# Gated cross-attention with running-max decay, then a SwiGLU and GELU feed-forward

A Trainium2 kernel in raw Bass, and a series of changes to it. Each change is traced through the code, then its result is given.

The kernel works on eight pairs of batch rows and keeps three pairs in flight: `batch(i, ...)` runs the feed-forward of pair `i`, the attention of `j = i + 1` and the gates of `g = i + 2`. The PE issues the products, ACT the table functions and copies, DVE the scans, norms and `lo` remainders; SP, with some help from ACT and Pool, moves data. From pair 2 on, `gates` writes strips in PSUM, `take_gate_strips` copies them out, `sort_gates` reorders them through DRAM into `gates_in`, and `soft_cap` and `softplus` turn them into `rows` and `f_row`. DVE then runs `scan_f`, `shift_g` and `scan_m` over those rows. All order across engines comes from cumulative semaphores, such as `s_gact` with three steps a pair, `s_scan` with six, and `s_lo` and `s_hi` with sixteen.

## The inputs

The reference program's inputs, by name, type and shape:

~~~text
x: float32 [16, 256, 256]
ctx_1024: float32 [16, 256, 256]
L0_xattn_ifgate_w: float32 [16, 768]
L0_xattn_ifgate_b: float32 [16]
L0_xattn_outnorm_w: float32 [256]
L0_ffn_w1_w: float32 [1024, 256]
L0_ffn_w1_s: float32 [1024]
L0_ffn_w2_w: float32 [1024, 256]
L0_ffn_w2_s: float32 [1024]
L0_ffn_h1_w: float32 [1024, 1024]
L0_ffn_h1_s: float32 [1024]
L0_ffn_h2_w: float32 [1024, 1024]
L0_ffn_h2_s: float32 [1024]
L0_ffn_w3_w: float32 [256, 1024]
L0_ffn_w3_s: float32 [256]
~~~

## The kernel

This version passes the check below. Parts that the changes do not touch are left out, as marked.

~~~python
from contextlib import ExitStack
import numpy as np
import concourse.bass as bass
from concourse import mybir
ALU = mybir.AluOpType
ACT = mybir.ActivationFunctionType
AX = mybir.AxisListType
F32 = mybir.dt.float32
F32R = mybir.dt.float32r
BF16 = mybir.dt.bfloat16
I32 = mybir.dt.int32
P = 128
BATCH, SEQ, DIM = 16, 256, 256
HEADS, DH = 8, 32
HID = 1024
TILES = SEQ // P
CH = DIM // P
KH = HID // P
ROWGRP = P // DH
DV = DH + 1
STRIP = 32
STRIPS = P // STRIP
CAP = 15.0
SCORE_SCALE = float(1.0 / np.sqrt(DH))
BACKEND_EPS, RMS_EPS, LN_EPS = 5e-05, 1e-06, 1e-05
MASKED = 1e30
RSQRT_SEED = 0x5F3759DF
W = 2
PAIRS = BATCH // W
NT = W * SEQ
Q = W * TILES
BH = W * HEADS
UNIT = 1024
# ... lines 34 to 38 left out
UNITS = UNIT_W3 + KH * DIM // UNIT
COLS = UNITS * UNIT
LOADS = ((0, 2), (0, 2), (1, 2), (1, 2), (1, 1), (1, 3), (2, 4), (2, 4), (3, 2))
LAYERS = 4
GELU = 4
STAGE = 4
RAW = 4
ROW_G, ROW_FLOOR, ROW_CHUNK = 0, 32, 64
ROWS = ROW_CHUNK + BH
GATE_COLS = ROW_FLOOR + BH
COMPARED_BEFORE_LAST = 6
RSQRT_STEPS = 11
NORM_STEPS = 3 + RSQRT_STEPS
MIX_STEPS = 8 + RSQRT_STEPS + 1
GATE_STEPS = 3
SCAN_STEPS = 6
RESIDUAL_STEPS = 3
MASK_STEPS = W * CH
EXP_STEPS = W * CH
SMAT_STEPS = W * ROWGRP
def build(nc, x, x_t, ctx_tok, ctx_t, gate_w, gate_b, outnorm_w, w_cols, scales, w3_s, out):
    with ExitStack() as stack:
        def sb(name, shape, dt=F32):
            return stack.enter_context(nc.sbuf_tensor(name, shape, dt))
        def sem(name):
            return stack.enter_context(nc.semaphore(name))
        x1_kept = nc.dram_tensor("x1_kept", [PAIRS, P, Q, DIM], F32, kind="Internal").ap()
        m_rows = nc.dram_tensor("m_rows", [BH, SEQ], F32, kind="Internal").ap()
        gate_rows = nc.dram_tensor("gate_rows", [P, P], F32, kind="Internal").ap()
        moment_rows = nc.dram_tensor("moment_rows", [2, P, Q], F32, kind="Internal").ap()
# ... lines 69 to 100 left out
        gw = sb("gw", [P, 2 * CH, STRIP])
        gates_in = sb("gates_in", [GATE_COLS, SEQ])
        scl = sb("scl", [P, 4, KH])
        gb_in = sb("gb_in", [GATE_COLS, 1])
# ... lines 105 to 116 left out
        ps_f = stack.enter_context(nc.psum_tensor("ps_f", [P, 4, NT], F32))
        ps_a = stack.enter_context(nc.psum_tensor("ps_a", [P, 4, NT], F32))
# ... lines 119 to 147 left out
        s_root = sem("s_root")
        s_z_first = sem("s_z_first")
        s_zT_first = sem("s_zT_first")
        s_zTe_first = sem("s_zTe_first")
        s_near_first = sem("s_near_first")
        s_z2_first = sem("s_z2_first")
        s_z2T_first = sem("s_z2T_first")
        s_z2hi_first = sem("s_z2hi_first")
        s_z2lo_first = sem("s_z2lo_first")
        s_gb = sem("s_gb")
        s_ident = sem("s_ident")
        s_wgt = [sem(f"s_wgt{n}") for n in range(LAYERS)]
        s_raw = [sem(f"s_raw{n}") for n in range(RAW)]
        s_inexact = sem("s_inexact")
        s_inexact_sum = sem("s_inexact_sum")
        s_inexact_all = sem("s_inexact_all")
        s_general = sem("s_general")
        s_unit = [sem(f"s_unit{n}") for n in range(STAGE)]
        s_x1in = sem("s_x1in")
        s_zin = sem("s_zin")
        s_xin = [sem(f"s_xin{n}") for n in range(2)]
        s_ctxT = [sem(f"s_ctxT{n}") for n in range(2)]
        s_v = sem("s_v")
        s_norm1 = sem("s_norm1")
        s_moments = sem("s_moments")
        s_moments_out = sem("s_moments_out")
        s_moments_in = sem("s_moments_in")
        s_xT = sem("s_xT")
        s_xT_centred = sem("s_xT_centred")
        s_z = sem("s_z")
        s_zT = sem("s_zT")
        s_zTe = sem("s_zTe")
        s_gate = sem("s_gate")
        s_gate_strips = sem("s_gate_strips")
        s_gate_out = sem("s_gate_out")
        s_gate_in = sem("s_gate_in")
        s_gates_clear = sem("s_gates_clear")
        s_gact = sem("s_gact")
        s_scan = sem("s_scan")
        s_mst = sem("s_mst")
        s_mall = [sem(f"s_mall{n}") for n in range(W)]
        s_colT = sem("s_colT")
        s_cols = sem("s_cols")
        s_ecols = sem("s_ecols")
        s_floor = sem("s_floor")
        s_mask = sem("s_mask")
        s_exp = sem("s_exp")
        s_qk = sem("s_qk")
        s_smat = sem("s_smat")
        s_kwt = sem("s_kwt")
        s_st = sem("s_st")
        s_state = sem("s_state")
        s_pv = sem("s_pv")
        s_farmm = sem("s_farmm")
        s_far = sem("s_far")
        s_near = sem("s_near")
        s_num = sem("s_num")
        s_mix = sem("s_mix")
        s_resid = sem("s_resid")
        s_x1kept = sem("s_x1kept")
        s_norm2 = sem("s_norm2")
        s_z2 = sem("s_z2")
        s_z2T = sem("s_z2T")
        s_z2hi = sem("s_z2hi")
        s_z2lo = sem("s_z2lo")
        s_a = sem("s_a")
        s_ab = sem("s_ab")
        s_silu = sem("s_silu")
        s_hf = sem("s_hf")
        s_hi1 = sem("s_hi1")
        s_lo1 = sem("s_lo1")
        s_mm = sem("s_mm")
        s_gelu = sem("s_gelu")
# ... lines 221 to 229 left out
        def first(j):
            return isinstance(j, int) and j == 0
        def zT(j):
            return work[:, 0:CH] if first(j) else zT_buf[:]
        def ctxT(j):
            return work[:, CH:2 * CH] if first(j) else ctxT_buf[:]
        def moment_spread(k):
            per_token = z[:].rearrange("p q d -> p (q d)").rearrange("p (k t q) -> p k q t", k=2, q=Q)[:, k]
            return per_token.rearrange("p (o q) t -> p o q t", o=1).to_broadcast([P, CH, Q, P])
        def by_tile(a):
            return a.rearrange("p c (q t) -> p c q t", q=Q)
        def plain(j):
            return j < W
# ... lines 243 to 248 left out
        FIRST_WEIGHED = (2, 3, 0, 1)
# ... lines 250 to 252 left out
        CENTRED = (2, 3)
        def gate_of(j):
            return ps_a[:, 3, 0:SEQ] if isinstance(j, int) and j == 1 else gate_out
        def x1_first(q):
            return ps_f[:, q, 0:DIM]
        def x_landed(j):
            return s_xin[j % 2], 16 * (j // 2 + j % 2)
        def spread_out(h):
            return ps_f[:, h // 2, h % 2 * SEQ:(h % 2 + 1) * SEQ]
        def score_out(j, b, rowgrp):
            return ps_f[:, rowgrp] if first(j) and b else ps_a[:, rowgrp]
        def value_out(j, b, t):
            if first(j):
                return (ps_f if b else ps_a)[:, 2 + t, 0:HEADS * DV]
            return ps_a[:, 2 + b, 0:HEADS * DV]
        def resident(i):
            return xs[i % 2] if isinstance(i, int) else xs[0]
        def turn_of(i):
            return 2 * i % 4 if isinstance(i, int) else 0
        def reuse(eng, semaphore, value):
            if not (isinstance(value, int) and value <= 0):
                eng.wait_ge(semaphore, value)
        def score_tiles(b):
            return decay[:, b * HEADS * SEQ:(b + 1) * HEADS * SEQ].rearrange("p (c r n) -> p c r n", c=CH, r=ROWGRP)
        def decay_of(b, h, t):
            at = ((b * HEADS + h) * TILES + t) * P
            return decay[:, at:at + P]
        ORDER = [u for n in range(N_W1) for u in (UNIT_W1 + n, UNIT_W2 + n)] + list(range(UNIT_H1, UNITS))
        PER_SLOT = [len(range(n, UNITS, STAGE)) for n in range(STAGE)]
        def weights_in(eng, layer):
            eng.wait_ge(s_wgt[layer], 16 * sum(n == layer for n, _ in LOADS))
        def unit_landed(i, u):
            q = ORDER.index(u)
            return s_unit[q % STAGE], 16 * (PER_SLOT[q % STAGE] * i + q // STAGE + 1)
        def load_general(eng):
            eng.wait_ge(s_general, 1)
            return eng.value_load(general[0:1, 0:1])
        def if_general(eng, path, flag=None):
            with eng.If((load_general(eng) if flag is None else flag) != 0):
                with eng.Fori(0, PAIRS) as i:
                    path(i)
        block = stack.enter_context(nc.Block())
        def raw(n):
            return decay[:, n % RAW * UNIT:(n % RAW + 1) * UNIT]
        def marks(n):
            return z[:].rearrange("p q d -> p (q d)")[:, n % 2 * UNIT // 2:(n % 2 + 1) * UNIT // 2].bitcast(BF16)
        @block.sync
        def _(sp):
            def load_z(j):
                if j > W:
                    sp.wait_ge(s_zTe, j)
                else:
                    sp.wait_ge(s_zT, j)
                sp.dma_start(z[:], x[j]).then_inc(s_zin, 16)
            def spread_moments(j):
                sp.wait_ge(s_moments, j - W + 1)
                reuse(sp, s_moments_in, 16 * (j - W))
                sp.dma_start(moment_rows.rearrange("k p q -> p k q"), moments[:]).then_inc(s_moments_out, 16)
                sp.wait_ge(s_moments_out, 16 * (j - W) + 16)
                sp.dma_start(z[:].rearrange("p q d -> p (q d)"),
                             moment_rows.rearrange("(o k) p q -> o (k p q)", o=1).to_broadcast([P, 2 * NT])).then_inc(s_moments_in, 16)
            def load_xT(j):
                sp.wait_ge(s_farmm, j)
                sp.dma_start(zT(j), x_t[j]).then_inc(s_xT, 16)
            def load_ctxT(j):
                reuse(sp, s_qk, W * j if j > 1 else 0)
                sp.dma_start(ctxT(j), ctx_t[j]).then_inc(s_ctxT[j % 2], 16)
            def load_v(j):
                reuse(sp, s_pv, Q * j)
                reuse(sp, s_kwt, j)
                sp.dma_start(v_aug[:], ctx_tok[j]).then_inc(s_v, 16)
            def load_x(j):
                reuse(sp, s_out, 16 * (j - 1))
                sp.dma_start(xs[j % 2][:], x[j]).then_inc(s_xin[j % 2], 16)
            def sort_gates(j):
                sp.wait_ge(s_gate_strips, j - W + 1)
                reuse(sp, s_gate_in, 16 * W * 2 * (j - W))
                sp.dma_start(gate_rows, gate_strips).then_inc(s_gate_out, 16)
                sp.wait_ge(s_gate_out, 16 * (j - W) + 16)
                if j == W:
                    sp.wait_ge(s_gates_clear, 1)
                else:
                    sp.wait_ge(s_gact, GATE_STEPS * (j - 1) + 1)
                by_head = gate_rows.rearrange("(b t y) n -> b y t n", b=W, t=TILES)
                for k, r0 in enumerate((ROW_G, ROW_FLOOR)):
                    for b in range(W):
                        at = slice(r0 + b * HEADS, r0 + (b + 1) * HEADS)
                        sp.dma_start(gates_in[at].rearrange("h (t n) -> h t n", t=TILES), by_head[b, k * HEADS:(k + 1) * HEADS])\
                          .then_inc(s_gate_in, 16)
            def keep_rows(j):
                sp.wait_ge(s_scan, SCAN_STEPS * j + 3)
                for b in range(W):
                    reuse(sp, s_mall[b], 16 * (j - 1))
                sp.dma_start(m_rows, m_row).then_inc(s_mst, 16)
            def spread_max(j):
                sp.wait_ge(s_mst, 16 * j)
                sp.wait_ge(s_pv, Q * j)
                if j == 1:
                    sp.wait_ge(s_mixed, 1)
                else:
                    sp.wait_ge(s_mix, MIX_STEPS * (j - 2) + 5)
                for b in range(W):
                    part = slice(b * HEADS, (b + 1) * HEADS)
                    sp.dma_start(decay[:, b * HEADS * SEQ:(b + 1) * HEADS * SEQ].rearrange("p (h t) -> p h t", h=HEADS),
                                 m_rows[part].rearrange("(o h) t -> o h t", o=1).to_broadcast([P, HEADS, SEQ]))\
                      .then_inc(s_mall[b], 16)
            def keep_x1(j):
                sp.wait_ge(s_resid, RESIDUAL_STEPS * (j + 1))
                sp.dma_start(x1_kept[j], xs[j % 2][:]).then_inc(s_x1kept, 16)
            def store(i):
                sp.wait_ge(s_y, W * (i + 1))
                sp.dma_start(out[i], xs[i % 2][:]).then_inc(s_out, 16)
            def store_last(i):
                for q in range(Q):
                    b, t = q // TILES, q % TILES
                    if t:
                        sp.wait_ge(s_y, W * i + b + 1)
                    else:
                        sp.wait_ge(s_tail_y, b + 1)
# ... lines 372 to 426 left out
                sp.sem_inc(s_alone, 1)
                sp.dma_start(xs[0][:], x1_kept[bass.ds(i, 1)].rearrange("b p q d -> (b p) q d")).then_inc(s_x1in, 16)
                for q, u in enumerate(ORDER):
                    if q < STAGE:
                        sp.wait_ge(s_ymm, Q * g)
                    elif q < 2 * STAGE:
                        sp.wait_ge(s_ab, KH * g + (KH // 2 if q < STAGE + 2 else KH))
                    else:
                        sp.wait_ge(s_mm, 2 * KH * g + q - 2 * STAGE + 1)
                    sp.sem_inc(s_alone, 1)
                    sp.dma_start(stage[:, q % STAGE * UNIT:(q % STAGE + 1) * UNIT], w_cols[:, u * UNIT:(u + 1) * UNIT])\
                      .then_inc(s_unit[q % STAGE], 16)
                sp.wait_ge(s_y, W * g + W)
                sp.sem_inc(s_alone, 1)
                sp.dma_start(out[bass.ds(i, 1)].rearrange("b p q d -> (b p) q d"), xs[0][:]).then_inc(s_out, 16)
                sp.wait_ge(s_out, 16 * g + 16)
                sp.sem_inc(s_alone, 1)
            if_general(sp, general_path, flag)
        @block.gpsimd
        def _(pool):
            pool.memset(gb_in[:], 0.0).then_inc(s_gb0, 1)
            def load_weights(loads):
                for n in loads:
                    layer, units = LOADS[n]
                    start = sum(u for _, u in LOADS[:n]) * UNIT
                    part = slice(start, start + units * UNIT)
                    pool.dma_start(wgt[:, part], w_cols[:, part]).then_inc(s_wgt[layer], 16)
            def place_gate_weights():
                pool.wait_ge(s_gw, 16)
                pool.wait_ge(s_gw_plain, 1)
                dst = gw_plain.rearrange("p c (k e) -> p c k e", k=2)[:, :, :, HEADS:2 * HEADS]
                src = gw_in.rearrange("p c (k g) -> p c k g", k=2)
                pool.tensor_copy(dst[:, 0:CH], src[:, 0:CH]).then_inc(s_gw_plain, 1)
                pool.tensor_tensor(dst[:, CH:2 * CH], src[:, CH:2 * CH], src[:, 2 * CH:3 * CH], ALU.add).then_inc(s_gw_plain, 1)
            def place_sorted_gate_weights():
                pool.memset(gw[:], 0.0).then_inc(s_gw_clear, 1)
                pool.memset(gates_in[:], 0.0).then_inc(s_gates_clear, 1)
                pool.wait_ge(s_gw_clear, 1)
                pool.tensor_copy(gw[:, 0:CH, 0:2 * HEADS], gw_in[:, 0:CH]).then_inc(s_gw_whole, 1)
                pool.tensor_tensor(gw[:, CH:2 * CH, 0:2 * HEADS], gw_in[:, CH:2 * CH], gw_in[:, 2 * CH:3 * CH], ALU.add).then_inc(s_gw_whole, 1)
            def weigh_keys(j):
                pool.wait_ge(s_ecols, j + 1)
                pool.wait_ge(s_v, 16 * j + 16)
                reuse(pool, s_z2T, j)
                for b in range(W):
                    w = e_cols[:, 0, 1, b * HEADS:(b + 1) * HEADS].rearrange("p (h o) -> p h o", o=1).to_broadcast([P, HEADS, DH])
                    last = pool.tensor_tensor(k_wt[:, b], v_aug[:, b * TILES, :, 0:DH], w, ALU.mult)
                last.then_inc(s_kwt, 1)
            def first_gain():
                pool.wait_ge(s_gain, 17)
                pool.wait_ge(s_qk, W)
                gain = gain_b[:].rearrange("p (h d) -> p h d", d=DH)
                for q, ready in enumerate((s_near_first, s_num_first, s_near, s_num)):
                    if q == TILES:
                        pool.wait_ge(s_floored, 1)
                    pool.wait_ge(ready, 1)
                    src = heads.rearrange("p (q h) e -> p q h e", q=Q)[:, q, :, 0:DH]
                    dst = gained.rearrange("p (q h d) -> p q h d", q=Q, h=HEADS)[:, q]
                    pool.tensor_tensor(dst, src, gain, ALU.mult).then_inc(s_gained, 1)
            pool.memset(ident[:], 0.0).then_inc(s_ident, 1)
            pool.memset(head_mask[:], SCORE_SCALE).then_inc(s_ident, 1)
            pool.memset(future[:], 0.0).then_inc(s_ident, 1)
            pool.memset(ones[:], 1.0).then_inc(s_ident, 1)
            pool.memset(gw_plain, 0.0).then_inc(s_gw_plain, 1)
            pool.wait_ge(s_ident, 4)
            pool.affine_select(out=ident[:], in_=ident[:], compare_op=ALU.not_equal, fill=1.0, base=0,
                               pattern=[[-1, P]], channel_multiplier=1).then_inc(s_ident, 1)
            pool.affine_select(out=future[:], in_=future[:], compare_op=ALU.is_ge, fill=MASKED, base=0,
                               pattern=[[1, P]], channel_multiplier=-1).then_inc(s_ident, 1)
            pool.affine_select(out=head_mask[:], in_=head_mask[:], compare_op=ALU.is_ge, fill=0.0, base=0,
                               pattern=[[0, CH], [-DH, ROWGRP], [0, DV]], channel_multiplier=1).then_inc(s_ident, 1)
            pool.wait_ge(s_ident, 7)
            pool.affine_select(out=head_mask[:], in_=head_mask[:], compare_op=ALU.is_ge, fill=0.0, base=DH - 1,
# ... lines 500 to 514 left out
            def general_path(i):
                pool.sem_inc(s_alone, 1)
            if_general(pool, general_path)
        @block.scalar
        def _(act):
            def take_zT(j):
# ... lines 521 to 528 left out
                act.activation(zT(j), source, ACT.Copy).then_inc(s_zTe, 1)
            def take_gate_strips(j):
                act.wait_ge(s_gate, j + 1)
                act.activation(gate_strips, strips_out, ACT.Copy).then_inc(s_gate_strips, 1)
            def soft_cap(j):
                if plain(j):
                    act.wait_ge(s_gate, j + 1)
                else:
                    act.wait_ge(s_gate_in, 16 * W * 2 * (j - W + 1))
                act.activation(rows[0:GATE_COLS], gate_of(j)[0:GATE_COLS] if plain(j) else gates_in[:], ACT.Tanh, bias=gb[:], scale=1.0 / CAP).then_inc(s_gact, 1)
            def softplus(j):
                act.preload_act_table_set("natural_log_exp_and_others")
                act.wait_ge(s_gact, GATE_STEPS * j + 1)
                if j >= 2:
                    act.wait_ge(s_num, j)
                if j == 1:
                    act.wait_ge(s_num, 1)
                act.activation(f_row, rows[ROW_FLOOR:GATE_COLS], ACT.Exp, scale=-CAP).then_inc(s_gact, 1)
                act.wait_ge(s_gact, GATE_STEPS * j + 2)
                act.activation(f_row, f_row, ACT.Ln, bias=1.0).then_inc(s_gact, 1)
            def take_cols(j):
                act.wait_ge(s_colT, j + 1)
                reuse(act, s_mask, MASK_STEPS * j)
                act.activation(cols[:].rearrange("p t r -> p (t r)"), rows_out, ACT.Copy)\
                   .then_inc(s_cols, 1)
            def decay_cols(j):
                act.wait_ge(s_cols, j + 1)
                reuse(act, s_num, j)
                for k, r0 in enumerate((ROW_FLOOR, ROW_CHUNK)):
                    last = act.activation(e_cols[:, :, k, :], cols[:, :, r0:r0 + BH], ACT.Exp)
                last.then_inc(s_ecols, 1)
# ... lines 560 to 564 left out
            def first_decays(c):
                act.wait_ge(s_mask, 2 * c + 2)
                part = decay[:, c * ROWGRP * SEQ:(c + 1) * ROWGRP * SEQ]
                act.activation(part, part, ACT.Exp, scale=-1.0).then_inc(s_exp, 1)
# ... lines 569 to 588 left out
            def take_near(j):
                dst = num[:].rearrange("p (b t e) -> p b t e", b=W, t=TILES)[:, :, 0]
                act.wait_ge(s_pv, Q * j + W)
                act.activation(dst, ps_a[:, 2:4, 0:HEADS * DV], ACT.Copy).then_inc(s_near, 1)
# ... lines 593 to 597 left out
            def keep_keys_part():
                act.wait_ge(s_keys_part, 1)
                act.activation(keys_part, gate_of(1)[0:GATE_COLS], ACT.Copy).then_inc(s_keys_kept, 1)
            def centre_first():
                act.wait_ge(s_mean, 1)
                for q in CENTRED:
                    act.activation(z2[:, q], x1_first(q), ACT.Identity, bias=minus_mean[:, q:q + 1]).then_inc(s_centred, 1)
# ... lines 605 to 618 left out
            def silu(i, m):
                bank = (turn_of(i) + 2 * m) % 4
                act.wait_ge(s_a, KH * i + m + 1)
                act.activation(work[:, m % 2], ps_f[:, bank], ACT.Silu, scale=scl[:, 0, m:m + 1]).then_inc(s_silu, 1)
            def hi_1(i, m):
                act.wait_ge(s_hf, KH * i + m + 1)
                act.activation(h_hi[0][:, m], work[:, 2 + m % 2], ACT.Copy).then_inc(s_hi1, 1)
            def gelu(i, layer, m):
                n = 2 * KH * i + KH * layer + m
                act.wait_ge(s_mm, n + 1)
                if layer == 0 and m < GELU:
                    act.wait_ge(s_lo1, KH * i + KH)
                else:
                    act.wait_ge(s_lo, n - GELU + 1)
                act.activation(work[:, m % GELU], ps_f[:, (turn_of(i) + m) % 4], ACT.Gelu,
                               scale=scl[:, 2 + layer, m:m + 1]).then_inc(s_gelu, 1)
                act.wait_ge(s_gelu, n + 1)
                act.activation(h_hi[1 - layer][:, m], work[:, m % GELU], ACT.Copy).then_inc(s_hi, 1)
            def batch(i, a_stage, g_stage):
                j, g = i + 1, i + 2
                for m in range(KH):
                    silu(i, m)
                    if m >= 1:
                        hi_1(i, m - 1)
                    if first(i) and m == 3:
                        take_cols(1)
                hi_1(i, KH - 1)
                if a_stage:
                    decay_cols(j)
                    for b in range(W):
                        decays(j, b)
                for m in range(KH):
                    gelu(i, 0, m)
                    if a_stage and m == 5:
                        take_near(j)
                for m in range(KH):
                    gelu(i, 1, m)
                    if g_stage and m == 2:
                        take_gate_strips(g)
                    if g_stage and m == 3:
                        soft_cap(g)
                        softplus(g)
                    if g_stage and m == 7:
                        take_cols(g)
                if a_stage:
                    take_z2T(j)
            act.dma_start(xs[0][:, TILES:Q], x[0][:, TILES:Q]).then_inc(s_x_first[1], 16)
            act.dma_start(ctxT(0), ctx_t[0]).then_inc(s_ctxT[0], 16)
            act.preload_act_table_set("natural_log_exp_and_others")
            root(0, nw[:, 1, 0:Q], nw[:, 0, 0:Q], nw[:, 3, 0:Q])
            act.preload_act_table_set("exp_and_others")
            take_zT(0)
            act.wait_ge(s_gb, 1)
            soft_cap(0)
            act.wait_ge(s_cleared, 2)
            softplus(0)
            keep_keys_part()
            take_cols(0)
            decay_cols(0)
            first_decays(0)
            masked_decays(0)
            first_decays(1)
            for bank in range(1, HEADS // 2):
                masked_decays(bank)
            act.wait_ge(s_gw_whole, 2)
            first_near(0, s_near_first)
            first_near(1, s_near)
            first_num_square()
            take_zT(1)
            root(1, rms[:, 1, 0:Q * HEADS], rms[:, 0, 0:Q * HEADS], rms[:, 3, 0:Q * HEADS])
            act.preload_act_table_set("exp_and_others")
            soft_cap(1)
            softplus(1)
            root(2, nw[:, 1, 0:Q], nw[:, 0, 0:Q], nw[:, 3, 0:Q])
            centre_first()
            scale_first()
# ... lines 695 to 699 left out
            def general_path(i):
                take_z2T(PAIRS + i)
                batch(PAIRS + i, False, False)
            if_general(act, general_path)
        @block.vector
        def _(dve):
            count = {}
            def link(chain, base, ins):
                count[chain] = count.get(chain, 0) + 1
                ins.then_inc(chain, 1)
                dve.wait_ge(chain, base + count[chain])
# ... lines 711 to 755 left out
            def norm_rsqrt(chain, j):
                rsqrt(chain, NORM_STEPS * j - NORM_STEPS, nw, Q)
                assert count[chain] == NORM_STEPS
# ... lines 759 to 769 left out
            def norm_1_apply(j):
                if plain(j):
                    dve.wait_ge(s_zT, j)
                norm_apply(j, xs[j], z, s_z)
            def keep_moments(j):
                reuse(dve, s_moments_out, 16 * (j - W))
                dve.tensor_copy(moments[:, 0], mv[:, :, 0])
                dve.tensor_copy(moments[:, 1], nw[:, 3, 0:Q]).then_inc(s_moments, 1)
# ... lines 778 to 783 left out
            def norm_2_stats(j, src):
                norm_stats(s_norm2, j, src)
            def norm_2_apply(j, src):
                norm_apply(j, src, z2, s_z2)
            def scan_f(j):
                dve.wait_ge(s_gact, GATE_STEPS * j + GATE_STEPS)
                n = SCAN_STEPS * j
                f = f_row
                dve.tensor_tensor_scan(f, f, f, 0.0, ALU.add, ALU.max).then_inc(s_scan, 1)
            def shift_g(j):
                n = SCAN_STEPS * j
                f = f_row
                dve.wait_ge(s_scan, n + 1)
                g = rows[ROW_G:ROW_G + BH]
                dve.scalar_tensor_tensor(g, g, CAP, f, ALU.mult, ALU.add).then_inc(s_scan, 1)
                dve.wait_ge(s_scan, n + 2)
            def scan_m(j):
                running_max(j)
                offsets(j)
            def running_max(j):
                n = SCAN_STEPS * j
                f, m = f_row, m_row
                g = rows[ROW_G:ROW_G + BH]
                reuse(dve, s_mst, 16 * (j - 1))
                dve.tensor_tensor_scan(m, g, g, -MASKED, ALU.max, ALU.max).then_inc(s_scan, 1)
                dve.wait_ge(s_scan, n + 3)
# ... lines 810 to 947 left out
            def mix_rsqrt(j):
                base = MIX_STEPS * (j - 1)
                rsqrt(s_mix, base, rms, Q * HEADS)
                link(s_mix, base, dve.tensor_tensor(den[:, 0], rms[:, 3], den[:, 1], ALU.mult))
                assert count[s_mix] == MIX_STEPS
            def residual(j):
                n = RESIDUAL_STEPS * j
                h = heads[:, :, 0:DH]
                per_head = den[:, 0].rearrange("p (h o) -> p h o", o=1).to_broadcast([P, Q * HEADS, DH])
                dve.tensor_tensor(h, h, per_head, ALU.mult).then_inc(s_resid, 1)
                dve.wait_ge(s_resid, n + 1)
                split = h.rearrange("p (q h) d -> p q h d", q=Q)
                gain = gain_b[:].rearrange("p (o h d) -> p o h d", o=1, d=DH).to_broadcast([P, Q, HEADS, DH])
                dve.tensor_tensor(split, split, gain, ALU.mult).then_inc(s_resid, 1)
                dve.wait_ge(s_resid, n + 2)
                dve.wait_ge(*x_landed(j))
                kept = xs[j % 2][:].rearrange("p q (h d) -> p (q h) d", d=DH)
                dve.tensor_tensor(kept, h, kept, ALU.add).then_inc(s_resid, 1)
                dve.wait_ge(s_resid, n + 3)
# ... lines 967 to 984 left out
            def lo_1(i, m):
                dve.wait_ge(s_hi1, KH * i + m + 1)
                dve.tensor_tensor(h_lo[0][:, m], work[:, 2 + m % 2], h_hi[0][:, m].bitcast(F32), ALU.subtract).then_inc(s_lo1, 1)
            def lo(i, layer, m):
                dve.wait_ge(s_hi, 2 * KH * i + KH * layer + m + 1)
                dve.tensor_tensor(h_lo[1 - layer][:, m], work[:, m % GELU], h_hi[1 - layer][:, m].bitcast(F32),
                                  ALU.subtract).then_inc(s_lo, 1)
# ... lines 992 to 1006 left out
            def decide():
                dve.wait_ge(s_inexact_all, 1)
                dve.tensor_scalar(general[:], ps_a[0:1, 0, 0:1], 0.0, None, ALU.is_gt).then_inc(s_general, 1)
# ... lines 1010 to 1035 left out
            def sum_inexact():
                dve.wait_ge(s_inexact, UNITS)
                dve.tensor_reduce(inexact_sum[:], inexact[:], AX.X, ALU.add).then_inc(s_inexact_sum, 1)
            def batch(i, a_stage, g_stage, last=False):
                j, g = i + 1, i + 2
                for m in range(KH):
                    swiglu(i, m)
                    if first(i) and m < W:
                        keep_first_x1(m)
                    if m >= 1:
                        lo_1(i, m - 1)
                lo_1(i, KH - 1)
                if a_stage:
                    masks(j)
                    floors(j)
                    weigh_scores(j, 0)
                for m in range(KH):
                    lo(i, 0, m)
                    if a_stage and m == 1:
                        weigh_scores(j, 1)
                    if g_stage and m == 3:
                        norm_1_stats(g)
                    if g_stage and m == 4:
                        norm_rsqrt(s_norm1, g)
                        keep_moments(g)
                    if a_stage and m == 5:
                        take_state(j)
                    if a_stage and m == 6:
                        take_far(j)
                    if g_stage and m == 6:
                        norm_in_place(g)
                    if a_stage and m == 7:
                        take_num(j)
                        mix_divide(j)
                    if last:
                        compare(COMPARED_BEFORE_LAST + m)
                if a_stage:
                    mix_square(j)
                    mix_rsqrt(j)
                    residual(j)
                    norm_2_stats(j, xs[j % 2])
                for m in range(KH):
                    lo(i, 1, m)
                    if a_stage and m == 1:
                        norm_rsqrt(s_norm2, j)
                        norm_2_apply(j, xs[j % 2])
                    if g_stage and m == 1:
                        scan_f(g)
                        shift_g(g)
                    if g_stage and m == 2:
                        scan_m(g)
                    if last:
                        compare(COMPARED_BEFORE_LAST + KH + m)
                    elif a_stage and not g_stage and m >= KH - COMPARED_BEFORE_LAST:
                        compare(m - KH + COMPARED_BEFORE_LAST)
                if last:
                    sum_inexact()
                if a_stage:
                    take_z2T(j)
                if last:
                    finish_last(i)
                else:
                    finish(i)
            dve.memset(rows[:], 0.0).then_inc(s_cleared, 1)
            dve.memset(state[:, 0:2 * SEQ], 0.0).then_inc(s_cleared, 1)
            first_norm_stats(xs[0])
            first_norm_apply(0, xs[0], z, s_z_first)
            dve.wait_ge(s_const, 16)
            dve.tensor_scalar(gb[:], gb_in[:], 1.0 / CAP, None, ALU.mult).then_inc(s_gb, 1)
            norm_1_stats(1)
            norm_rsqrt(s_norm1, 1)
            norm_1_apply(1)
            scan_f(0)
            shift_g(0)
            scan_m(0)
            dve.wait_ge(s_ident, 8)
            first_masks()
            floors(0)
            weigh_scores(0, 0)
            take_state(0)
            weigh_scores(0, 1)
            take_far(0)
            first_num(0)
            first_num(1)
            first_divide()
# ... lines 1121 to 1124 left out
            first_norm_2_stats()
            scan_f(1)
            first_norm_2_apply()
            shift_g(1)
            running_max(1)
            take_z2T(0)
# ... lines 1131 to 1144 left out
        def _(pe):
# ... lines 1146 to 1164 left out
            def turn_z2(j):
                pe.wait_ge(s_z2, j)
                turn(z2, ps_a[:, 0:CH], s_z2T)
# ... lines 1168 to 1190 left out
            def plain_gates_normed(j):
                if not first(j):
                    pe.wait_ge(s_zTe, j + 1)
                plain_gates(j, zT(j), 0).then_inc(s_gate, 1)
            def add_keys_part():
                pe.wait_ge(s_keys_kept, 1)
                pe.wait_ge(s_num_first, 1)
                pe.matmul(gate_of(1)[0:GATE_COLS], ident[0:GATE_COLS, 0:GATE_COLS], keys_part, start=True, stop=False)
# ... lines 1199 to 1227 left out
            def gates(j):
                pe.wait_ge(s_gw_whole, 2)
                pe.wait_ge(s_ctxT[j % 2], 16 * (j // 2) + 16)
                pe.wait_ge(s_zTe, j + 1)
                pe.wait_ge(s_num, j)
                for base, source in ((CH, ctxT(j)), (0, zT(j))):
                    for c in range(CH):
                        for n in range(STRIPS):
                            strip = slice(n * STRIP, (n + 1) * STRIP)
                            last = pe.matmul(strips_out[strip], gw[:, base + c], source[:, c, n * P:(n + 1) * P],
                                             start=(base == CH and c == 0), stop=(base == 0 and c == CH - 1))
                last.then_inc(s_gate, 1)
# ... lines 1240 to 1244 left out
            def scores(j, b):
                if b == 0:
                    pe.wait_ge(s_zTe, j + 1)
                    pe.wait_ge(s_cols, j + 1)
                    reuse(pe, s_z2lo, j)
                    reuse(pe, s_num, j)
                elif first(j):
                    pe.wait_ge(s_exp, EXP_STEPS)
# ... lines 1253 to 1290 left out
            def values(j, t, b):
                if t == 1:
                    pe.wait_ge(s_near, j + 1)
                for h in range(HEADS):
                    last = values_of_head(j, b, h, t)
                last.then_inc(s_pv, 1)
# ... lines 1297 to 1310 left out
            def moving(a, as_is):
                return a.bitcast(F32) if as_is else a
            def swiglu(i, m, as_is):
                bank = (turn_of(i) + 2 * m) % 4
                if m == 1:
                    reuse(pe, s_ysc, W * i)
                if m >= 2:
                    pe.wait_ge(s_hf, KH * i + m - 1)
# ... lines 1319 to 1371 left out
            def count_inexact():
                pe.wait_ge(s_inexact_sum, 1)
                pe.matmul(ps_a[0:1, 0, 0:1], inexact_sum[:], ones[:], start=True, stop=True).then_inc(s_inexact_all, 1)
# ... lines 1375 to 1391 left out
                        part(0, t, range(KH - 1))
                    for t in range(TILES):
                        part(0, t, range(KH - 1, KH)).then_inc(s_ymm, 1)
                    count_inexact()
                    for t in range(TILES):
                        part(1, t, range(KH)).then_inc(s_ymm, 1)
                    return
                for b in range(W):
                    part(b, 0, range(KH - 1))
                for b in range(W):
                    part(b, 0, range(KH - 1, KH)).then_inc(s_ymm, 1)
                for b in range(W):
                    part(b, 1, range(KH)).then_inc(s_ymm, 1)
            def batch(i, a_stage, g_stage, as_is=False, last=False):
                j, g = i + 1, i + 2
                if as_is:
                    pe.wait_ge(s_y, W * i)
                weights_in(pe, 0)
                if not first(i):
                    pe.wait_ge(s_z2lo, i + 1)
                if first(i):
                    first_swiglu()
                for m in range(1 if first(i) else 0, KH):
                    swiglu(i, m, as_is)
                    if first(i) and m == 2:
                        turn_rows(1)
                    if a_stage and m == 4:
                        scores(j, 0)
                def after_2(m):
                    if a_stage and m == 3:
                        scores(j, 1)
                    if a_stage and m == 5:
                        make_state(j)
                        values(j, 0, 0)
                        values(j, 0, 1)
                def after_3(m):
                    if g_stage and m == 2:
                        gates(g)
                    if a_stage and m == 7:
                        turn_z2(j)
                    if g_stage and m == 7:
                        turn_rows(g)
                def within_2(m):
                    if a_stage and m == 7:
                        read_state(j)
                        values(j, 1, 0)
                        values(j, 1, 1)
                def between_2(k):
                    pass
                def between_3(k):
                    pass
                def within_3(m):
                    pass
                weights_in(pe, 1)
                hidden_layer(i, 0, as_is, between_2, within_2, after_2)
                weights_in(pe, 2)
                hidden_layer(i, 1, as_is, between_3, within_3, after_3)
                weights_in(pe, 3)
                project(i, as_is, last)
            def keep_clock(products, bank):
                for _ in range(products):
                    pe.matmul(bank[:, 0:P], ident[:], ident[:], start=True, stop=True)
            def keep_clock_wide(products, bank):
                moving_in = ident[:].rearrange("p (o n) -> p o n", o=1).to_broadcast([P, NT // P, P])
                for _ in range(products):
                    pe.matmul(bank.rearrange("p (o n) -> p o n", o=NT // P), ident[:], moving_in, start=True, stop=True)
            pe.wait_ge(s_ident, 5)
            keep_clock_wide(2, ps_f[:, 3])
            keep_clock(2, ps_f[:, 3])
            plain_gates_keys(0)
            turn_first(z, s_z_first, s_zT_first, s_zT)
            keep_clock(2, ps_f[:, 3])
            plain_gates_normed(0)
# ... lines 1465 to 1498 left out
            def general_path(i):
                turn_z2(PAIRS + i)
                batch(PAIRS + i, False, False, as_is=True)
            if_general(pe, general_path)
def kernel(x, ctx_1024, L0_xattn_ifgate_w, L0_xattn_ifgate_b, L0_xattn_outnorm_w, L0_ffn_w1_w, L0_ffn_w1_s, L0_ffn_w2_w,
# ... lines 1504 to 1506 left out
    def tok(a):
        return np.ascontiguousarray(np.asarray(a).reshape(PAIRS, Q, P, DIM).transpose(0, 2, 1, 3))
# ... lines 1509 to 1513 left out
    def up(w):
        return np.asarray(w).reshape(N_W1, KH // N_W1, P, CH, P).transpose(0, 4, 1, 3, 2).reshape(N_W1, P, UNIT)
    def square(w):
        return np.asarray(w).reshape(KH, P, KH, P).transpose(0, 3, 2, 1).reshape(KH, P, UNIT)
    def down(w):
        n = KH * DIM // UNIT
        return np.asarray(w).reshape(DIM, n, KH // n, P).transpose(1, 3, 2, 0).reshape(n, P, UNIT)
# ... lines 1521 to 1536 left out
    args = {n: nc.dram_tensor(n, a.shape, F32, kind="ExternalInput").ap() for n, a in arrays.items()}
    out = nc.dram_tensor("out", (PAIRS, P, Q, DIM), F32, kind="ExternalOutput").ap()
# ... lines 1539 to 1542 left out
~~~

## The check

Each version is built for the chip and then run in the instruction-level simulator with its race detector on. The run must end, and the outputs must be finite and agree with the reference within bounds. A version can fail by a data race (a PSUM bank conflict among them), a semaphore race, a deadlock, NaN or inf, wrong values, a read of memory that it has not written, or a refusal by the build. The simulator fills memory that was never written with NaN and refuses most reads of bytes that still belong to an earlier tile.

## Change 1, to the kernel above

~~~diff
--- before.py
+++ after.py
@@ -1074,6 +1074,9 @@
                     mix_rsqrt(j)
                     residual(j)
                     norm_2_stats(j, xs[j % 2])
+                if g_stage:
+                    scan_f(g)
+                    shift_g(g)
                 for m in range(KH):
                     lo(i, 1, m)
                     if a_stage and m == 1:
~~~

The change adds calls of `scan_f(g)` and `shift_g(g)` before the second `lo` loop of the vector `batch`, and keeps the existing calls at `m == 1`. Two things are to be checked: whether `s_scan` advances by exactly `SCAN_STEPS` per pair, as its waiters count, and whether `f_row` and `rows[ROW_G:ROW_G + BH]` hold the once-scanned and once-shifted gates when `scan_m(g)` reads them.

`SCAN_STEPS` is 6, so `n` is 12 at pair 2. The added `scan_f(2)` brings `s_scan` to 13; the added `shift_g(2)` waits for `n + 1`, which is 13, brings it to 14 and waits for 14. The kept calls at `m == 1` use the same `n` and add two more, so the pair makes eight increments where its waiters count six.

The second `scan_f(2)` finds `s_gact` at 9 already and rewrites `f_row`. The second `shift_g(2)` again waits for 13, but DVE has already waited for 14, so the wait passes while the scan is in flight. Its `scalar_tensor_tensor(g, g, CAP, f, ...)` then reads `f_row` with no order after that write. The Trainium skill's page "VectorE: DVE Perf Modes" says that the drain between two DVE instructions does not make such a read safe.

The repeated scan and shift would also corrupt the gates, and `keep_rows(2)`, waiting for 15, would start before `running_max(2)`. Both faults show later: the outputs are compared after the run, and 15 needs the second scan to complete.

Verdict: it fails with a data race.

Result: the version failed with a data race.

~~~text
RaceCondition: Single-core race (core 0)
READ(state) without proper synchronization with prior op WRITE(state) which is DVE instruction #265, but this READ is only synchronized with DVE instructions through #264.
Prior Instruction I-2477 : DVE TensorScalarPtr wait:S[s_gact]>=9 out=[dt.float32@state_set:[[528, 16], [1, 256]]] in=[dt.float32@state_set:[[528, 16], [1, 256]], 0, dt.float32@state_set:[[528, 16], [1, 256]]] op0=AluOpType.add reverse0=False op1=AluOpType.max reverse1=False apply_transpose=False is_tensor_scalar_addr=False is_scalar_tensor_tensor=True is_tensor_tensor_scan=True negate_second_output=False  update:S[s_scan]++1
[cut]
~~~

## Change 2, to the kernel above

~~~diff
--- before.py
+++ after.py
@@ -1079,9 +1079,6 @@
                     if a_stage and m == 1:
                         norm_rsqrt(s_norm2, j)
                         norm_2_apply(j, xs[j % 2])
-                    if g_stage and m == 1:
-                        scan_f(g)
-                        shift_g(g)
                     if g_stage and m == 2:
                         scan_m(g)
                     if last:
~~~

The change removes the calls of `scan_f(g)` and `shift_g(g)` at `m == 1` from the second `lo` loop of the vector `batch`. Two things are to be checked: whether `rows[ROW_G:ROW_G + BH]` and `f_row` hold the shifted and scanned gates when `scan_m(g)` reads them, and whether `s_scan` reaches the counts that `running_max(g)` and `keep_rows(g)` wait for.

`scan_f` holds the DVE wait `dve.wait_ge(s_gact, GATE_STEPS * j + GATE_STEPS)`, and `shift_g` turns `rows[ROW_G:ROW_G + BH]` into `CAP` times itself plus `f_row`. With both calls gone from `batch`, DVE at `i = 0` goes from `lo(0, 1, 2)` into `scan_m(2)`. There `running_max(2)`, ahead of its scan, waits only for `s_mst` at 16, which concerns pair 1, and reads `g` from `rows`. `lo(0, 1, 2)` waited for `s_hi` at 8 + 2 + 1 = 11, the copy that ends `gelu(0, 1, 2)`. ACT issues `soft_cap(2)`, whose Tanh writes `rows[0:GATE_COLS]`, only after `gelu(0, 1, 3)`. No wait orders the read of `rows` against that write, so the two race, and the gates of pair 2 are neither shifted nor scanned.

At pair 2 `n` is 12. The increments 13 and 14 were those of the removed calls, so the maximum itself raises `s_scan` to 13. `running_max(2)` then waits for 15, as does `keep_rows(2)`, and neither wait can pass. That stall is met second, because the unordered read is issued ahead of the wait.

Verdict: it fails with a data race.

Result: the version failed with a data race.

~~~text
RaceCondition: Single-core race (core 0)
READ(rows) without proper synchronization with prior op WRITE(rows) which is Activation instruction #100, but this READ is only synchronized with Activation instructions through #96.
Prior Instruction I-812 : ACT Activation wait:S[s_gate_in]>=64 out=[dt.float32@rows_set:[[256, 48], [1, 256]]] in=[dt.float32@gates_in_set:[[256, 48], [1, 256]], dt.float32@gb_set:[[1, 48], [1, 1]], 0.06666666666666667, 0] func=ActivationFunctionType.Tanh  update:S[s_gact]++1
[cut]
~~~

## Change 3, to the kernel above

~~~diff
--- before.py
+++ after.py
@@ -653,9 +653,9 @@
                         take_near(j)
                 for m in range(KH):
                     gelu(i, 1, m)
+                    if g_stage and m == 1:
+                        take_gate_strips(g)
                     if g_stage and m == 2:
-                        take_gate_strips(g)
-                    if g_stage and m == 3:
                         soft_cap(g)
                         softplus(g)
                     if g_stage and m == 7:
@@ -1079,9 +1079,6 @@
                     if a_stage and m == 1:
                         norm_rsqrt(s_norm2, j)
                         norm_2_apply(j, xs[j % 2])
-                    if g_stage and m == 1:
-                        scan_f(g)
-                        shift_g(g)
                     if g_stage and m == 2:
                         scan_m(g)
                     if last:
@@ -1425,7 +1422,7 @@
                         values(j, 0, 0)
                         values(j, 0, 1)
                 def after_3(m):
-                    if g_stage and m == 2:
+                    if g_stage and m == 1:
                         gates(g)
                     if a_stage and m == 7:
                         turn_z2(j)
~~~

The change issues `gates(g)`, `take_gate_strips(g)`, `soft_cap(g)` and `softplus(g)` one step earlier, and removes the calls of `scan_f(g)` and `shift_g(g)` from the vector `batch`. Two things are to be checked: whether `strips_out` is free when `gates(g)` writes it after `m == 1`, and whether `s_scan` and the gate rows are at the state that `scan_m(g)` and `keep_rows(g)` expect.

`gates` carries its own waits, among them `pe.wait_ge(s_num, j)`, which is 2 for pair 2. The call moves ahead of product 2 and these waits move with it; its last matmul raises `s_gate`, and `take_gate_strips(2)` waits for `s_gate` at 3 before it reads `strips_out`. What guarded the strips inside the call guards them still, and the fault is elsewhere.

`scan_f` held the DVE wait for `s_gact` at 9. Without it, DVE at `i = 0`, `m == 2` issues `lo(0, 1, 2)` and then `running_max(2)`. The first waits for `s_hi` at 11, raised by the copy that ends `gelu(0, 1, 2)`; the second waits for `s_mst` at 16, which concerns pair 1. ACT now issues `soft_cap(2)` directly after that copy, and its Tanh writes `rows[0:GATE_COLS]`. `running_max(2)` reads `rows[ROW_G:ROW_G + BH]`, one ACT instruction short of being ordered: a data race on `rows`.

A second fault follows. `n` is 12 and the two removed increments are missing, so `s_scan` stands at 13 where `running_max(2)` and `keep_rows(2)` wait for 15. The read comes before that wait.

Verdict: it fails with a data race.

Result: the version failed with a data race.

~~~text
RaceCondition: Single-core race (core 0)
READ(rows) without proper synchronization with prior op WRITE(rows) which is Activation instruction #98, but this READ is only synchronized with Activation instructions through #97.
Prior Instruction I-807 : ACT Activation wait:S[s_gate_in]>=64 out=[dt.float32@rows_set:[[256, 48], [1, 256]]] in=[dt.float32@gates_in_set:[[256, 48], [1, 256]], dt.float32@gb_set:[[1, 48], [1, 1]], 0.06666666666666667, 0] func=ActivationFunctionType.Tanh  update:S[s_gact]++1
[cut]
~~~
